# A change to a kernel

A Trainium2 kernel in Tile for eight cores. Each change is traced through the code before it is run; then its result is given, and at the end why.

## The inputs

From the reference program:

~~~python
kernel_name = 'mk_seq_preln_d1_jaxref_r4_a7e169'
~~~

The reference program's inputs, by name, type and shape, before any split over the cores:

~~~text
L0_attn_x: bfloat16 [4, 512, 512]
L0_attn_w_qkv: bfloat16 [512, 1536]
L0_attn_w_out: bfloat16 [512, 512]
L0_attn_ln_scale: bfloat16 [32]
L0_attn_ln_bias: bfloat16 [32]
L0_ffn_gate_weight: bfloat16 [16, 512]
L0_ffn_expert_bias: bfloat16 [16]
L0_ffn_gate_proj: bfloat16 [16, 256, 512]
L0_ffn_up_proj: bfloat16 [16, 256, 512]
L0_ffn_down_proj: bfloat16 [16, 512, 256]
L0_ffn_shared_gate: bfloat16 [256, 512]
L0_ffn_shared_up: bfloat16 [256, 512]
L0_ffn_shared_down: bfloat16 [512, 256]
~~~

## The kernel

This version passes the check below. Lines that stand in the diff are not repeated here, as marked.

~~~python
import numpy as np
import ml_dtypes
import concourse.bass as bass
from concourse import mybir
from concourse.libnrt import (
    PhysicalAddress,
    get_dma_mask_from_physical,
    logical_to_physical_core_id,
)
F32 = mybir.dt.float32
BF16 = mybir.dt.bfloat16
ALU = mybir.AluOpType
# ... lines 13 to 43 stand in the diff
    wqkv, wout = ins["L0_attn_w_qkv"], ins["L0_attn_w_out"]
    lns, lnb = ins["L0_attn_ln_scale"], ins["L0_attn_ln_bias"]
    gw, eb = ins["L0_ffn_gate_weight"], ins["L0_ffn_expert_bias"]
    gp, up, dp = ins["L0_ffn_gate_proj"], ins["L0_ffn_up_proj"], ins["L0_ffn_down_proj"]
    sg, su, sd = ins["L0_ffn_shared_gate"], ins["L0_ffn_shared_up"], ins["L0_ffn_shared_down"]
    out = outs[0]
    V = nc.vector
    PE, SP, POOL = mybir.EngineType.PE, mybir.EngineType.SP, mybir.EngineType.Pool
# ... lines 52 to 118 stand in the diff
            V.bn_stats(out=st[:], in_=src)
            V.bn_aggr(out=mv[:], in_=st[:])
# ... lines 121 to 246 stand in the diff
            I32 = mybir.dt.int32
            V.tensor_scalar(out=v[:], in0=var, scalar1=1e-5, scalar2=None, op0=ALU.add)
            V.tensor_scalar(out=y[:].bitcast(I32), in0=v[:].bitcast(I32), scalar1=1, scalar2=-1, op0=ALU.logical_shift_right, op1=ALU.bitwise_xor)
            V.tensor_tensor(out=y[:].bitcast(I32), in0=y[:].bitcast(I32), in1=magic[:], op=ALU.add)
# ... lines 251 to 285 stand in the diff
                V.tensor_copy(out=ebf[:], in_=ebb[:])
# ... lines 287 to 292 stand in the diff
            hi = sp.tile([128, 8], F32, name="hi")
            lo = sp.tile([128, 8], F32, name="lo")
            V.tensor_tensor(out=hi[:], in0=pr[:, :, 0], in1=pr[:, :, 1], op=ALU.max)
            V.tensor_tensor(out=lo[:], in0=pr[:, :, 0], in1=pr[:, :, 1], op=ALU.min)
            s01 = sp.tile([128, 8], F32, name="s01")
            V.tensor_add(out=s01[:], in0=hi[:], in1=lo[:])
            hv = hi[:].rearrange("p (m j) -> p m j", j=2)
            sv = s01[:].rearrange("p (m j) -> p m j", j=2)
            gs = sp.tile([128, 4], F32, name="gs")
            g2 = sp.tile([128, 4], F32, name="g2")
            V.tensor_add(out=gs[:], in0=hv[:, :, 0], in1=hv[:, :, 1])
            V.tensor_tensor(out=g2[:], in0=sv[:, :, 0], in1=sv[:, :, 1], op=ALU.max)
            V.tensor_tensor(out=gs[:], in0=gs[:], in1=g2[:], op=ALU.max)
            gv = gs[:].rearrange("p (m j) -> p m j", j=2)
            gh = sp.tile([128, 2], F32, name="gh")
# ... lines 308 to 313 stand in the diff
            V.tensor_tensor(out=th2[:], in0=gl[:, 0:1], in1=gl[:, 1:2], op=ALU.max)
            V.tensor_tensor(out=th[:], in0=th[:], in1=th2[:], op=ALU.max)
            pen = sp.tile([128, 4], F32, name="pen")
            V.tensor_scalar(out=pen[:], in0=gs[:], scalar1=th[:], scalar2=None, op0=ALU.is_ge)
            V.tensor_scalar(out=pen[:], in0=pen[:], scalar1=-1.0, scalar2=1e30, op0=ALU.add, op1=ALU.mult)
            mk = sp.tile([128, 16], F32, name="mk")
            V.tensor_tensor(
                out=mk[:].rearrange("p (g i) -> p g i", i=4),
                in0=bi[:].rearrange("p (g i) -> p g i", i=4),
                in1=pen[:].unsqueeze(2).broadcast_to([128, 4, 4]),
                op=ALU.add,
            )
            t8 = sp.tile([128, 8], F32, name="t8")
            V.max(out=t8[:], in_=mk[:])
            cw = sp.tile([128, 16], F32, name="cw")
            ws = sp.tile([128, 1], F32, name="ws")
            V.scalar_tensor_tensor(out=cw[:], in0=mk[:], scalar=t8[:, 3:4], in1=sc[:], op0=ALU.is_ge, op1=ALU.mult)
# ... lines 331 to 392 stand in the diff
                    ad = PhysicalAddress.from_phys(to)
                    if r:
                        cc.remote_dma(
                            fbuf[:, r, :],
                            fo[:],
                            remote_sem=cc.sems[0],
                            pid=ad.pnc,
                            routing_id=ad.rid,
                            dma_engine_mask=get_dma_mask_from_physical(arm.pa.phys, to),
                        )
                    else:
# ... lines 404 to 439 stand in the diff
~~~

## The check

Each version is built for the chip and then run in the instruction-level simulator with its race detector on. The run must end, and the outputs must be finite and agree with the reference within bounds. A version can fail by a data race, a semaphore race, a deadlock, NaN or inf, wrong values, a read of memory that it has not written, or a refusal by the build. The simulator fills memory that was never written with NaN and refuses most reads of bytes that still belong to an earlier tile. Tile gives a tile its slot at its first write; tiles of one tag take their slots in the order in which the code first writes them, while other ready work may be reordered; a deadlock over slots is found when the kernel is built.

## Change 1, to the kernel above

~~~diff
--- before.py
+++ after.py
@@ -13,31 +13,46 @@
 ACT = mybir.ActivationFunctionType
 AX = mybir.AxisListType
 GROUPS = [list(range(8))]
-ALL3 = ("core_a", "core_b", "hbm")
+NE = 16
 def input_shard_spec():
-    return {
-        "L0_attn_x": (("core_a", "core_b"), None, None),
-        "L0_ffn_gate_proj": (ALL3, None, None),
-        "L0_ffn_up_proj": (ALL3, None, None),
-        "L0_ffn_down_proj": (ALL3, None, None),
-    }
-def _consts():
-    bf = ml_dtypes.bfloat16
+    return {"L0_attn_x": (("core_a", "core_b"), None, None)}
+def _rope():
     n, d = 512, 32
     inv = 1.0 / 10000.0 ** (np.arange(0, d, 2, dtype=np.float32) / d)
     t = np.arange(n, dtype=np.float32)[:, None] * inv[None, :].astype(np.float32)
     cos, sin = np.cos(t).T, np.sin(t).T
     c = np.tile(np.concatenate([cos, cos], 0), (4, 1))
-    s2 = np.tile(np.concatenate([sin, -sin], 0), (4, 1))
+    s = np.tile(np.concatenate([sin, -sin], 0), (4, 1))
+    return c, s
+def _consts():
+    c, s = _rope()
     p = np.arange(128)
     same = (p[:, None] // 32) == (p[None, :] // 32)
     mean = same / 32.0
     swap = (p[None, :] == ((p // 32) * 32 + (p % 32 + 16) % 32)[:, None]).astype(np.float32)
-    m1 = np.eye(128) - mean
-    m2 = swap - mean
-    ident = np.eye(128)
-    mask = (p[None, :] >= p[:, None]).astype(np.float32)
-    return np.concatenate([c, s2, m1, m2, mean, ident, mask], axis=1).astype(bf)
+    return np.concatenate([np.eye(128), c, s, np.eye(128) - mean, swap - mean, mean], axis=1).astype(ml_dtypes.bfloat16)
+def _half_consts():
+    c, s = _rope()
+    p = np.arange(128)
+    tri = (p[None, :] >= p[:, None]).astype(np.float32)
+    rows = []
+    for half in range(2):
+        parts = []
+        for P in range(2):
+            b = (2 * P + half) * 128
+            parts += [c[:, b : b + 128], s[:, b : b + 128]]
+        parts += [tri, np.zeros_like(tri)] if half == 0 else [np.ones_like(tri), tri]
+        rows.append(np.concatenate(parts, axis=1))
+    return np.stack(rows, axis=1).astype(ml_dtypes.bfloat16)
+def drive(gens, skew=1):
+    live, waiting, tick = [], list(gens), 0
+    while live or waiting:
+        if waiting and tick % skew == 0:
+            live.append(waiting.pop(0))
+        tick += 1
+        for g in list(live):
+            if next(g, "end") == "end":
+                live.remove(g)
 def kernel(tc, ins, outs):
     nc = tc.nc
     x = ins["L0_attn_x"]
@@ -52,67 +67,75 @@
     pid = nc.partition_id(engines=[SP, PE])
     half = pid % 2
     cst_d = nc.inline_tensor(_consts(), name="consts")
+    hc_d = nc.inline_tensor(_half_consts(), name="half_consts")
     with (
         tc.tile_pool(name="const", bufs=1) as cp,
         tc.tile_pool(name="big", bufs=1) as bp,
         tc.tile_pool(name="work", bufs=3) as wp,
         tc.tile_pool(name="small", bufs=2) as sp,
-        tc.tile_pool(name="psum", bufs=8, space=bass.MemoryType.PSUM) as pa,
+        tc.tile_pool(name="psum", bufs=1, space=bass.MemoryType.PSUM) as pp,
     ):
+        bufs = {"a": 4, "m": 3, "y": 1}
+        def psum(shape, dt, name, tag):
+            return pp.tile(shape, dt, name=name, tag=tag, bufs=bufs[tag])
         nc.scalar.preload_act_table_set("natural_log_exp_and_others")
-        xb = bp.tile([128, 4, 512], BF16, name="xb")
+        xb = bp.tile([128, 4, 512], BF16, name="xb", tag="w4a")
         xv = x[0, :, :].rearrange("(t p) e -> p t e", p=128)
+        cst = cp.tile([128, 2 * 512 + 4 * 128], BF16, name="cst")
+        wqk = bp.tile([128, 3, 4, 512], BF16, name="wqk", tag="w12")
+        wsrc = wqkv[:, :].rearrange("(k p) (t c) -> p k t c", p=128, t=3)
+        hc = cp.tile([128, 6, 128], BF16, name="hc")
         nc.sync.dma_start(out=xb[:, 0:2, :], in_=xv[:, 0:2, :])
-        cst = cp.tile([128, 2 * 512 + 5 * 128], BF16, name="cst")
         nc.sync.dma_start(out=cst[:], in_=cst_d[:, :])
-        cosT, sinT = cst[:, 0:512], cst[:, 512:1024]
-        m1, m2 = cst[:, 1024:1152], cst[:, 1152:1280]
-        mavg, ident, mask = cst[:, 1280:1408], cst[:, 1408:1536], cst[:, 1536:1664]
-        wq = bp.tile([128, 3, 4, 256], BF16, name="wq")
-        wsrc = wqkv[:, :].rearrange("(k p) (t s c) -> p k t s c", p=128, t=3, s=2)
-        for t in range(3):
-            nc.sync.dma_start(out=wq[:, t], in_=wsrc[:, :, t, bass.ds(half, 1), :].rearrange("p k s c -> p k (s c)"))
+        nc.sync.dma_start(out=wqk[:, 1], in_=wsrc[:, :, 1, :])
+        nc.sync.dma_start(out=hc[:].rearrange("p a c -> p (a c)"), in_=hc_d[:, :, :][:, bass.ds(half, 1), :].rearrange("p s c -> p (s c)"))
+        nc.sync.dma_start(out=wqk[:, 0], in_=wsrc[:, :, 0, :])
+        nc.sync.dma_start(out=wqk[:, 2], in_=wsrc[:, :, 2, :])
         nc.sync.dma_start(out=xb[:, 2:4, :], in_=xv[:, 2:4, :])
+        ident, cosT, sinT = cst[:, 0:128], cst[:, 128:640], cst[:, 640:1152]
+        m1, m2, mavg = cst[:, 1152:1280], cst[:, 1280:1408], cst[:, 1408:1536]
         lnp = cp.tile([128, 2], BF16, name="lnp")
         for h in range(4):
             nc.gpsimd.dma_start(out=lnp[h * 32 : (h + 1) * 32, 0:1], in_=lns[:].rearrange("(p o) -> p o", o=1))
             nc.gpsimd.dma_start(out=lnp[h * 32 : (h + 1) * 32, 1:2], in_=lnb[:].rearrange("(p o) -> p o", o=1))
         lnf = cp.tile([128, 2], F32, name="lnf")
-        ebb = cp.tile([128, 16], BF16, name="ebb")
-        nc.sync.dma_start(out=ebb[:], in_=eb[:].rearrange("(o e) -> o e", o=1).broadcast_to([128, 16]))
-        wo = bp.tile([128, 4, 512], BF16, name="wo")
-        wo_src = wout[:, :].rearrange("(s g p) e -> p s g e", s=2, p=128)
-        nc.sync.dma_start(out=wo[:, 0:2, :], in_=wo_src[:, bass.ds(half, 1), :, :].rearrange("p s g e -> p (s g) e"))
-        nc.sync.dma_start(out=wo[:, 2:4, :], in_=wo_src[:, bass.ds(1 - half, 1), :, :].rearrange("p s g e -> p (s g) e"))
-        xo = bp.tile([128, 2, 512], BF16, name="xo")
-        xo_src = x[0, :, :].rearrange("(q s p) e -> p q s e", q=2, p=128)
-        nc.sync.dma_start(out=xo[:], in_=xo_src[:, :, bass.ds(half, 1), :].rearrange("p q s e -> p q (s e)"))
         eps = cp.tile([128, 1], F32, name="eps")
         V.memset(eps[:], 1e-5)
         magic = cp.tile([128, 1], mybir.dt.int32, name="magic")
         V.memset(magic[:], 0x5F3759DF + 1)
+        va = bp.tile([128, 4, 16, 33], BF16, name="va")
+        nc.gpsimd.memset(va[:, :, :, 32:33], 1.0)
         gwT = bp.tile([128, 4, 16], BF16, name="gwT")
         sgT = bp.tile([128, 4, 256], BF16, name="sgT")
         suT = bp.tile([128, 4, 256], BF16, name="suT")
         sdT = bp.tile([128, 2, 512], BF16, name="sdT")
-        gT = bp.tile([128, 2, 4, 256], BF16, name="gT")
-        uT = bp.tile([128, 2, 4, 256], BF16, name="uT")
-        dT = bp.tile([128, 2, 2, 512], BF16, name="dT")
         nc.sync.dma_start_transpose(out=gwT[:], in_=gw[:, :])
         nc.sync.dma_start_transpose(out=sgT[:], in_=sg[:, :])
         nc.sync.dma_start_transpose(out=suT[:], in_=su[:, :])
         nc.sync.dma_start_transpose(out=sdT[:], in_=sd[:, :])
-        for e in range(2):
-            nc.sync.dma_start_transpose(out=gT[:, e], in_=gp[e, :, :])
-            nc.sync.dma_start_transpose(out=uT[:, e], in_=up[e, :, :])
-            nc.sync.dma_start_transpose(out=dT[:, e], in_=dp[e, :, :])
-        va = bp.tile([128, 4, 8, 33], BF16, name="va")
-        for t in range(4):
-            nc.gpsimd.memset(va[:, t, :, 32:33], 1.0)
-        fa = [bp.tile([128, 8, 512], BF16, name="fa0")]
-        fbs = [bp.tile([128, 8, 256], BF16, name=f"fb{i}") for i in range(2)]
-        for t_ in (fa[0], *fbs):
-            nc.gpsimd.memset(t_[:], 0.0)
+        gT, uT, dT = [], [], []
+        def load_pair(e2):
+            g_ = bp.tile([128, 4, 512], BF16, name=f"gT{e2}")
+            u_ = bp.tile([128, 4, 512], BF16, name=f"uT{e2}")
+            d_ = bp.tile([128, 2, 1024], BF16, name=f"dT{e2}")
+            pair = slice(2 * e2, 2 * e2 + 2)
+            nc.sync.dma_start_transpose(out=g_[:], in_=gp[pair, :, :].rearrange("e i h -> (e i) h"))
+            nc.sync.dma_start_transpose(out=u_[:], in_=up[pair, :, :].rearrange("e i h -> (e i) h"))
+            nc.sync.dma_start_transpose(out=d_[:], in_=dp[pair, :, :].rearrange("e h i -> (e h) i"))
+            for e in range(2):
+                gT.append(g_[:, :, e * 256 : (e + 1) * 256])
+                uT.append(u_[:, :, e * 256 : (e + 1) * 256])
+                dT.append(d_[:, :, e * 512 : (e + 1) * 512])
+        load_pair(0)
+        wo = bp.tile([128, 4, 512], BF16, name="wo", tag="w4b")
+        nc.sync.dma_start(out=wo[:], in_=wout[:, :].rearrange("(g p) e -> p g e", p=128))
+        xo = bp.tile([128, 2, 512], BF16, name="xo")
+        xo_src = x[0, :, :].rearrange("(q s p) e -> p q s e", q=2, p=128)
+        nc.sync.dma_start(out=xo[:], in_=xo_src[:, :, bass.ds(half, 1), :].rearrange("p q s e -> p q (s e)"))
+        ebb = cp.tile([128, 16], BF16, name="ebb")
+        nc.sync.dma_start(out=ebb[:], in_=eb[:].rearrange("(o e) -> o e", o=1).broadcast_to([128, 16]))
+        for e2 in range(1, NE // 2):
+            load_pair(e2)
         def stats(src):
             st = sp.tile([128, 6], F32, name="st")
             mv = sp.tile([128, 2], F32, name="mv")
@@ -121,126 +144,10 @@
             return mv
         def normalize(dst, src, mv, rstd):
             V.tensor_scalar(out=dst, in0=src, scalar1=mv[:, 0:1], scalar2=rstd[:], op0=ALU.subtract, op1=ALU.mult)
-        kT, qT, oT, x2T, xall, cwa, rsd, x2s, x2p, oPs = [], [], [], [], [], [], [], [], [], []
-        x2 = bp.tile([128, 2, 512], F32, name="x2")
-        rsd = bp.tile([128, 2, 512], F32, name="rsd")
-        def qkv(P):
-            xnT = bp.tile([128, 4, 256], BF16, name=f"xnT{P}")
-            for t in range(2):
-                mv = stats(xb[:, 2 * P + t, :])
-                rstd = sp.tile([128, 1], F32, name="rstd")
-                nc.scalar.activation(out=rstd[:], in_=mv[:, 1:2], func=ACT.Ln, bias=eps[:])
-                nc.scalar.activation(out=rstd[:], in_=rstd[:], func=ACT.Exp, scale=-0.5)
-                xn = wp.tile([128, 512], BF16, name="xn")
-                normalize(xn[:], xb[:, 2 * P + t, :], mv, rstd)
-                tp = pa.tile([128, 4, 128], BF16, name="tp", tag="a")
-                for k in range(4):
-                    nc.tensor.transpose(tp[:, k, :], xn[:, k * 128 : (k + 1) * 128], ident)
-                nc.scalar.copy(out=xnT[:, :, t * 128 : (t + 1) * 128], in_=tp[:])
-            cos_b = cosT[:, P * 256 : (P + 1) * 256].unsqueeze(1).broadcast_to([128, 2, 256])
-            sin_b = sinT[:, P * 256 : (P + 1) * 256].unsqueeze(1).broadcast_to([128, 2, 256])
-            if P == 0:
-                V.tensor_copy(out=lnf[:], in_=lnp[:])
-            for t in range(2):
-                ps = pa.tile([128, 2, 256], F32, name="ps", tag="a")
-                for g in range(2):
-                    for k in range(4):
-                        nc.tensor.matmul(ps[:, g], lhsT=wq[:, t, k, g * 128 : (g + 1) * 128], rhs=xnT[:, k, :], start=k == 0, stop=k == 3)
-                raw = wp.tile([128, 2, 256], BF16, name="raw")
-                nc.scalar.copy(out=raw[:], in_=ps[:])
-                t1 = wp.tile([128, 2, 256], BF16, name="t1")
-                t2 = wp.tile([128, 2, 256], BF16, name="t2")
-                V.tensor_mul(out=t1[:], in0=raw[:], in1=cos_b)
-                V.tensor_mul(out=t2[:], in0=raw[:], in1=sin_b)
-                pc = pa.tile([128, 2, 256], F32, name="pc", tag="a")
-                nc.tensor.matmul(pc[:], lhsT=m1, rhs=t1[:], start=True, stop=False)
-                nc.tensor.matmul(pc[:], lhsT=m2, rhs=t2[:], start=False, stop=True)
-                sq = wp.tile([128, 2, 256], BF16, name="sq")
-                nc.scalar.activation(out=sq[:], in_=pc[:], func=ACT.Square)
-                pv = pa.tile([128, 2, 256], F32, name="pv", tag="a")
-                nc.tensor.matmul(pv[:], lhsT=mavg, rhs=sq[:], start=True, stop=True)
-                rs = wp.tile([128, 2, 256], F32, name="rs")
-                nc.scalar.activation(out=rs[:], in_=pv[:], func=ACT.Ln, bias=eps[:])
-                nc.scalar.activation(out=rs[:], in_=rs[:], func=ACT.Exp, scale=-0.5)
-                nrm = wp.tile([128, 2, 256], BF16, name="nrm")
-                V.scalar_tensor_tensor(out=nrm[:], in0=pc[:], scalar=lnf[:, 0:1], in1=rs[:], op0=ALU.mult, op1=ALU.mult)
-                fin = bp.tile([128, 2, 256], BF16, name=f"qk{t}{P}")
-                V.tensor_scalar(out=fin[:], in0=nrm[:], scalar1=lnf[:, 1:2], scalar2=None, op0=ALU.add)
-                (qT, kT)[t].append(fin)
-            for t in range(2):
-                ps = pa.tile([128, 256], F32, name="psv", tag="a")
-                for k in range(4):
-                    nc.tensor.matmul(ps[:], lhsT=xnT[:, k, t * 128 : (t + 1) * 128], rhs=wq[:, 2, k, :], start=k == 0, stop=k == 3)
-                nc.scalar.copy(out=va[:, 2 * P + t, :, 0:32], in_=ps[:].rearrange("p (h d) -> p h d", h=8))
-        def attention(P):
-            o_T = bp.tile([128, 2, 2, 128], BF16, name=f"oT{P}")
-            banks = [[(0, 0, 0), (1, 1, 256)]] if P == 0 else [[(0, 0, 0), (1, 0, 256)], [(2, 0, 0), (3, 1, 256)]]
-            for g in range(2):
-                o = pa.tile([128, 2, 4, 33], F32, name="o", tag="a")
-                for hp in range(2):
-                    av = {}
-                    for bi_, bank in enumerate(banks):
-                        tiles = [pa.tile([128, 512], F32, name="s", tag="a") for _ in range(2)]
-                        w = max(off + (2 - q0) * 128 for _, q0, off in bank)
-                        for j, q0, off in bank:
-                            for i in range(2):
-                                r = (hp * 2 + i) * 32
-                                nc.tensor.matmul(
-                                    tiles[i][:, off : off + (2 - q0) * 128],
-                                    lhsT=kT[j // 2][r : r + 32, g, (j % 2) * 128 : (j % 2) * 128 + 128],
-                                    rhs=qT[P][r : r + 32, g, q0 * 128 : 256],
-                                    start=True,
-                                    stop=True,
-                                )
-                        for i in range(2):
-                            s2 = wp.tile([128, 512], BF16, name="s2", bufs=4)
-                            nc.scalar.activation(out=s2[:, 0:w], in_=tiles[i][:, 0:w], func=ACT.Square)
-                            if bi_ == len(banks) - 1:
-                                dg = s2[:].rearrange("p (b c) -> p b c", c=256)[:, :, 0:128]
-                                V.tensor_mul(out=dg, in0=dg, in1=mask.unsqueeze(1).broadcast_to([128, 2, 128]))
-                            a = wp.tile([128, 512], BF16, name="a", bufs=6)
-                            V.tensor_mul(out=a[:, 0:w], in0=s2[:, 0:w], in1=s2[:, 0:w])
-                            for j, q0, off in bank:
-                                for qb in range(q0, 2):
-                                    av[i, qb, j] = a[:, off + (qb - q0) * 128 : off + (qb - q0) * 128 + 128]
-                    for i in range(2):
-                        h = hp * 2 + i
-                        for qb in range(2):
-                            n = 2 * P + qb
-                            for j in range(n + 1):
-                                nc.tensor.matmul(o[:, qb, h, :], lhsT=av[i, qb, j], rhs=va[:, j, g * 4 + h, :], start=j == 0, stop=j == n)
-                rec = sp.tile([128, 2, 4], F32, name="rec")
-                V.reciprocal(out=rec[:], in_=o[:, :, :, 32])
-                on = wp.tile([128, 2, 128], BF16, name="on")
-                for qb in range(2):
-                    V.tensor_mul(
-                        out=on[:, qb].rearrange("p (h d) -> p h d", h=4),
-                        in0=o[:, qb, :, 0:32],
-                        in1=rec[:, qb].unsqueeze(2).broadcast_to([128, 4, 32]),
-                    )
-                tp = pa.tile([128, 2, 128], BF16, name="tpo", tag="a")
-                for qb in range(2):
-                    nc.tensor.transpose(tp[:, qb, :], on[:, qb, :], ident)
-                V.tensor_copy(out=o_T[:, :, g, :], in_=tp[:])
-            oT.append(o_T)
-        def exchange(P):
-            oP = bp.tile([128, 2, 128], BF16, name=f"oP{P}")
-            with tc.collective(replica_groups=GROUPS, shared_outs=[oP[:]], sems=1, stream=f"pair{P}") as cc:
-                for arm in tc.SwitchCoreId([POOL], n=256):
-                    r = arm.logical % 8
-                    to = logical_to_physical_core_id(arm.logical ^ 1, arm.node_id_4, trn_type="TRN2")
-                    ad = PhysicalAddress.from_phys(to)
-                    cc.remote_dma(
-                        oP[:],
-                        oT[P][:, 1 - r % 2, :, :],
-                        remote_sem=cc.sems[0],
-                        pid=ad.pnc,
-                        routing_id=ad.rid,
-                        dma_engine_mask=get_dma_mask_from_physical(arm.pa.phys, to),
-                    )
-                cc.wait_inc(cc.sems[0], 16, acquire=[oP[:]])
-            oPs.append(oP)
-        def rsqrt(dst, var):
+        def act_rsqrt(dst, src):
+            nc.scalar.activation(out=dst, in_=src, func=ACT.Ln, bias=eps[:])
+            nc.scalar.activation(out=dst, in_=dst, func=ACT.Exp, scale=-0.5)
+        def dve_rsqrt(dst, var):
             v = sp.tile([128, 1], F32, name="nv")
             y = sp.tile([128, 1], F32, name="ny")
             b = sp.tile([128, 1], F32, name="nb")
@@ -251,35 +158,152 @@
             for it in range(3):
                 V.scalar_tensor_tensor(out=b[:], in0=y[:], scalar=v[:], in1=y[:], op0=ALU.mult, op1=ALU.mult)
                 V.tensor_scalar(out=b[:], in0=b[:], scalar1=-0.5, scalar2=1.5, op0=ALU.mult, op1=ALU.add)
-                V.tensor_mul(out=(dst if it == 2 else y)[:], in0=y[:], in1=b[:])
-        lgs = {}
-        def outproj(P):
-            ps = pa.tile([128, 512], F32, name="pso", tag="a")
-            for g in range(2):
-                nc.tensor.matmul(ps[:], lhsT=oT[P][:, bass.ds(half, 1), g, :].rearrange("p s t -> p (s t)"), rhs=wo[:, g, :], start=g == 0, stop=False)
-            for g in range(2):
-                nc.tensor.matmul(ps[:], lhsT=oPs[P][:, g, :], rhs=wo[:, 2 + g, :], start=False, stop=g == 1)
+                V.tensor_mul(out=dst if it == 2 else y[:], in0=y[:], in1=b[:])
+        xnT = [bp.tile([128, 4, 2, 128], BF16, name=f"xnT{P}") for P in range(2)]
+        kT = [bp.tile([128, 4, 256], BF16, name=f"kT{P}") for P in range(2)]
+        qT = [bp.tile([128, 4, 128], BF16, name=f"qT{P}") for P in range(2)]
+        def ln1(b, tag):
+            mv = stats(xb[:, b, :])
+            rstd = sp.tile([128, 1], F32, name="rstd")
+            act_rsqrt(rstd[:], mv[:, 1:2])
+            xn = wp.tile([128, 512], BF16, name="xn")
+            normalize(xn[:], xb[:, b, :], mv, rstd)
+            yield
+            tp = psum([128, 4, 128], BF16, "tp", tag)
+            for k in range(4):
+                nc.tensor.transpose(tp[:, k, :], xn[:, k * 128 : (k + 1) * 128], ident)
+            nc.scalar.copy(out=xnT[b // 2][:, :, b % 2, :], in_=tp[:])
+            yield
+        def rope_norm(fill, cos_b, sin_b, fin, shape, t1tag, t2tag):
+            ps = psum(shape, F32, "ps", t1tag)
+            fill(ps)
+            yield
+            raw = wp.tile(shape, BF16, name="raw")
+            nc.scalar.copy(out=raw[:], in_=ps[:])
+            t1 = wp.tile(shape, BF16, name="t1")
+            t2 = wp.tile(shape, BF16, name="t2")
+            V.tensor_mul(out=t1[:], in0=raw[:], in1=cos_b)
+            V.tensor_mul(out=t2[:], in0=raw[:], in1=sin_b)
+            yield
+            pc = psum(shape, F32, "pc", t2tag)
+            nc.tensor.matmul(pc[:], lhsT=m1, rhs=t1[:], start=True, stop=False)
+            nc.tensor.matmul(pc[:], lhsT=m2, rhs=t2[:], start=False, stop=True)
+            sq = wp.tile(shape, BF16, name="sq")
+            nc.scalar.activation(out=sq[:], in_=pc[:], func=ACT.Square)
+            yield
+            pv = psum(shape, F32, "pv", t1tag)
+            nc.tensor.matmul(pv[:], lhsT=mavg, rhs=sq[:], start=True, stop=True)
+            rs = wp.tile(shape, F32, name="rs", bufs=2)
+            act_rsqrt(rs[:], pv[:])
+            yield
+            nrm = wp.tile(shape, BF16, name="nrm")
+            V.scalar_tensor_tensor(out=nrm[:], in0=pc[:], scalar=lnf[:, 0:1], in1=rs[:], op0=ALU.mult, op1=ALU.mult)
+            V.tensor_scalar(out=fin, in0=nrm[:], scalar1=lnf[:, 1:2], scalar2=None, op0=ALU.add)
+            yield
+        def k_unit(P, gg):
+            def fill(ps):
+                for i in range(2):
+                    for k in range(4):
+                        nc.tensor.matmul(ps[:, i], lhsT=wqk[:, 1, k, (gg * 2 + i) * 128 : (gg * 2 + i + 1) * 128], rhs=xnT[P][:, k], start=k == 0, stop=k == 3)
+            cos_b = cosT[:, P * 256 : (P + 1) * 256].unsqueeze(1).broadcast_to([128, 2, 256])
+            sin_b = sinT[:, P * 256 : (P + 1) * 256].unsqueeze(1).broadcast_to([128, 2, 256])
+            return rope_norm(fill, cos_b, sin_b, kT[P][:, gg * 2 : gg * 2 + 2, :], [128, 2, 256], "m", "a")
+        def q_unit(P):
+            def fill(ps):
+                for g in range(4):
+                    for k in range(4):
+                        nc.tensor.matmul(
+                            ps[:, g],
+                            lhsT=wqk[:, 0, k, g * 128 : (g + 1) * 128],
+                            rhs=xnT[P][:, k, bass.ds(half, 1), :].rearrange("p s t -> p (s t)"),
+                            start=k == 0,
+                            stop=k == 3,
+                        )
+            cos_b = hc[:, 2 * P, :].unsqueeze(1).broadcast_to([128, 4, 128])
+            sin_b = hc[:, 2 * P + 1, :].unsqueeze(1).broadcast_to([128, 4, 128])
+            return rope_norm(fill, cos_b, sin_b, qT[P][:], [128, 4, 128], "m", "a")
+        def v_unit(b, tag):
+            ps = psum([128, 512], F32, "psv", tag)
+            for k in range(4):
+                nc.tensor.matmul(ps[:], lhsT=xnT[b // 2][:, k, b % 2, :], rhs=wqk[:, 2, k, :], start=k == 0, stop=k == 3)
+            yield
+            nc.scalar.copy(out=va[:, b, :, 0:32], in_=ps[:].rearrange("p (h d) -> p h d", h=16))
+            yield
+        oT = [bp.tile([128, 4, 128], BF16, name=f"oT{P}") for P in range(2)]
+        def attention(P, stag, otag):
+            nj = 2 * P + 2
+            nh = 2 if P == 0 else 1
+            mk = hc[:, 4:6, :].unsqueeze(1).broadcast_to([128, nh, 2, 128])
+            state = {}
+            def scores(h0):
+                s = psum([128, nh, nj, 128], F32, "s", stag)
+                for h in range(h0, h0 + nh):
+                    r, g = (h % 4) * 32, h // 4
+                    for j in range(nj):
+                        nc.tensor.matmul(
+                            s[:, h - h0, j, :],
+                            lhsT=kT[j // 2][r : r + 32, g, (j % 2) * 128 : (j % 2) * 128 + 128],
+                            rhs=qT[P][r : r + 32, g, :],
+                            start=True,
+                            stop=True,
+                        )
+                s2 = wp.tile([128, nh, nj, 128], BF16, name="s2", bufs=4)
+                nc.scalar.activation(out=s2[:], in_=s[:], func=ACT.Square)
+                dg = s2[:, :, nj - 2 : nj, :]
+                V.tensor_mul(out=dg, in0=dg, in1=mk)
+                a = wp.tile([128, nh, nj, 128], BF16, name="a", bufs=4)
+                V.tensor_mul(out=a[:], in0=s2[:], in1=s2[:])
+                return a
+            def values(h0, a):
+                for h in range(h0, h0 + nh):
+                    if h % 8 == 0:
+                        state["o"] = psum([128, 8, 33], F32, "o", otag)
+                    o = state["o"]
+                    for j in range(nj):
+                        nc.tensor.matmul(o[:, h % 8, :], lhsT=a[:, h - h0, j, :], rhs=va[:, j, h, :], start=j == 0, stop=j == nj - 1)
+                    if h % 8 == 7:
+                        rec = sp.tile([128, 8], F32, name="rec")
+                        V.reciprocal(out=rec[:], in_=o[:, :, 32])
+                        on = wp.tile([128, 8, 32], BF16, name="on")
+                        V.tensor_mul(out=on[:], in0=o[:, :, 0:32], in1=rec[:].unsqueeze(2).broadcast_to([128, 8, 32]))
+                        tp = psum([128, 2, 128], BF16, "tpo", otag)
+                        for i in range(2):
+                            nc.tensor.transpose(tp[:, i, :], on[:, i * 4 : i * 4 + 4, :].rearrange("p h d -> p (h d)"), ident)
+                        V.tensor_copy(out=oT[P][:, h // 8 * 2 : h // 8 * 2 + 2, :], in_=tp[:])
+            pend = []
+            for h0 in range(0, 16, nh):
+                pend.append((h0, scores(h0)))
+                yield
+                if len(pend) > 2:
+                    values(*pend.pop(0))
+                    yield
+            for p_ in pend:
+                values(*p_)
+                yield
+        x2 = bp.tile([128, 2, 512], F32, name="x2")
+        x2T = [bp.tile([128, 4, 128], BF16, name=f"x2T{P}") for P in range(2)]
+        cwb = [bp.tile([128, NE, 128], BF16, name="cwb0", tag="w4c"), None]
+        ebf = cp.tile([128, 16], F32, name="ebf")
+        def outproj(P, tag):
+            ps = psum([128, 512], F32, "pso", tag)
+            for g in range(4):
+                nc.tensor.matmul(ps[:], lhsT=oT[P][:, g, :], rhs=wo[:, g, :], start=g == 0, stop=g == 3)
             V.tensor_add(out=x2[:, P, :], in0=ps[:], in1=xo[:, P, :])
+            yield
             mv = stats(x2[:, P, :])
             rstd = sp.tile([128, 1], F32, name="rstd2")
-            rsqrt(rstd, mv[:, 1:2])
-            xn = wp.tile([128, 512], BF16, name="xn2")
+            (act_rsqrt if P == 0 else dve_rsqrt)(rstd[:], mv[:, 1:2])
+            yield
+            xn = wp.tile([128, 512], BF16, name="xn2", bufs=1)
             normalize(xn[:], x2[:, P, :], mv, rstd)
-            tp = pa.tile([128, 4, 128], BF16, name="tp2", tag="a")
+            yield
+            tp = psum([128, 4, 128], BF16, "tp2", tag)
             for k in range(4):
                 nc.tensor.transpose(tp[:, k, :], xn[:, k * 128 : (k + 1) * 128], ident)
-            x2t = bp.tile([128, 4, 128], BF16, name=f"x2T{P}")
-            nc.scalar.copy(out=x2t[:], in_=tp[:])
-            x2T.append(x2t)
-        def allgather(P):
-            xa = bp.tile([128, 8, 4, 128], BF16, name=f"xall{P}")
-            with tc.collective(replica_groups=GROUPS, shared_outs=[xa[:]], sems=1, stream=f"ag{P}") as cc:
-                inc = cc.remote_dma_broadcast_einops(xa[:], x2T[P][:], remote_sem=cc.sems[0], repeat="R p k t -> S p R k t")
-                cc.wait_inc(cc.sems[0], inc, acquire=[xa[:]])
-            xall.append(xa)
-        ebf = cp.tile([128, 16], F32, name="ebf")
-        def router(P):
-            lg = pa.tile([128, 16], F32, name="lg", tag="a")
+            nc.scalar.copy(out=x2T[P][:], in_=tp[:])
+            yield
+        def router(P, tag):
+            lg = psum([128, 16], F32, "lg", tag)
             for k in range(4):
                 nc.tensor.matmul(lg[:], lhsT=x2T[P][:, k, :], rhs=gwT[:, k, :], start=k == 0, stop=k == 3)
             if P == 0:
@@ -287,6 +311,7 @@
             sc = sp.tile([128, 16], F32, name="sc")
             nc.scalar.activation(out=sc[:], in_=lg[:], func=ACT.Tanh, scale=0.5)
             V.tensor_scalar(out=sc[:], in0=sc[:], scalar1=0.5, scalar2=0.5, op0=ALU.mult, op1=ALU.add)
+            yield
             bi = sp.tile([128, 16], F32, name="bi")
             V.tensor_add(out=bi[:], in0=sc[:], in1=ebf[:])
             pr = bi[:].rearrange("p (m i) -> p m i", i=2)
@@ -308,6 +333,7 @@
             gl = sp.tile([128, 2], F32, name="gl")
             V.tensor_tensor(out=gh[:], in0=gv[:, :, 0], in1=gv[:, :, 1], op=ALU.max)
             V.tensor_tensor(out=gl[:], in0=gv[:, :, 0], in1=gv[:, :, 1], op=ALU.min)
+            yield
             th = sp.tile([128, 1], F32, name="th")
             th2 = sp.tile([128, 1], F32, name="th2")
             V.tensor_tensor(out=th[:], in0=gh[:, 0:1], in1=gh[:, 1:2], op=ALU.min)
@@ -331,62 +357,51 @@
             V.tensor_reduce(out=ws[:], in_=cw[:], axis=AX.X, op=ALU.add)
             V.tensor_scalar(out=ws[:], in0=ws[:], scalar1=1e-20, scalar2=None, op0=ALU.add)
             V.reciprocal(out=ws[:], in_=ws[:])
-            cws = bp.tile([128, 8, 2], F32, name=f"cws{P}")
-            V.tensor_scalar(out=cws[:].rearrange("p r e -> p (r e)"), in0=cw[:], scalar1=ws[:], scalar2=2.5, op0=ALU.mult, op1=ALU.mult)
-            ca = bp.tile([128, 8, 2], F32, name=f"cwa{P}")
-            with tc.collective(replica_groups=GROUPS, shared_outs=[ca[:]], sems=1, stream=f"cw{P}") as cc:
-                inc = cc.remote_dma_broadcast_einops(ca[:], cws[:], remote_sem=cc.sems[0], rearrange="R p S e -> S p R e")
-                cc.wait_inc(cc.sems[0], inc, acquire=[ca[:]])
-            cwa.append(ca)
-        def glu(gw_, uw_, rhs, n, hT):
+            cwn = sp.tile([128, 16], BF16, name="cwn")
+            V.tensor_scalar(out=cwn[:], in0=cw[:], scalar1=ws[:], scalar2=2.5, op0=ALU.mult, op1=ALU.mult)
+            yield
+            if P == 1:
+                cwb[1] = bp.tile([128, NE, 128], BF16, name="cwb1", tag="w4b")
+            for q4 in range(4):
+                ps = psum([128, 4, 128], F32, "pcw", tag)
+                for i in range(4):
+                    e = q4 * 4 + i
+                    nc.tensor.matmul(ps[:, i, :], lhsT=cwn[:, e : e + 1].broadcast_to([128, 128]), rhs=ident, start=True, stop=True)
+                nc.scalar.copy(out=cwb[P][:, q4 * 4 : q4 * 4 + 4, :], in_=ps[:])
+                yield
+        def up_proj(P, e):
+            g_, u_ = (gT[e], uT[e]) if e >= 0 else (sgT, suT)
+            gu = psum([128, 2, 2, 128], F32, "gu", "m")
+            for t, w_ in enumerate((g_, u_)):
+                for m in range(2):
+                    for k in range(4):
+                        nc.tensor.matmul(gu[:, t, m, :], lhsT=w_[:, k, m * 128 : (m + 1) * 128], rhs=x2T[P][:, k, :], start=k == 0, stop=k == 3)
+            sl = wp.tile([128, 2, 128], BF16, name="sl")
+            nc.scalar.activation(out=sl[:], in_=gu[:, 0], func=ACT.Silu)
+            hT = wp.tile([128, 2, 128], BF16, name="hT", bufs=4 if P == 0 else 10, tag=f"hT{P}")
+            if e >= 0:
+                sw = wp.tile([128, 2, 128], BF16, name="sw")
+                V.tensor_mul(out=sw[:], in0=sl[:], in1=cwb[P][:, e, :].unsqueeze(1).broadcast_to([128, 2, 128]))
+                sl = sw
+            V.tensor_mul(out=hT[:], in0=gu[:, 1], in1=sl[:])
+            return hT
+        def down_proj(e, y, hT, f0, f1):
+            d_ = dT[e] if e >= 0 else sdT
             for m in range(2):
-                pg = pa.tile([128, n], F32, name="pg", tag="a")
-                pu = pa.tile([128, n], F32, name="pu", tag="a")
-                for ps, w_ in ((pg, gw_), (pu, uw_)):
-                    for k in range(4):
-                        nc.tensor.matmul(ps[:], lhsT=w_[:, k, m * 128 : (m + 1) * 128], rhs=rhs(k), start=k == 0, stop=k == 3)
-                sl = wp.tile([128, n], BF16, name="sl")
-                nc.scalar.activation(out=sl[:], in_=pg[:], func=ACT.Silu)
-                V.tensor_mul(out=hT[:, m, :], in0=pu[:], in1=sl[:])
-        def shared(P):
-            hT = wp.tile([128, 2, 128], BF16, name="hTs")
-            glu(sgT, suT, lambda k: x2T[P][:, k, :], 128, hT)
-            ps = pa.tile([128, 512], F32, name="pss", tag="a")
-            for m in range(2):
-                nc.tensor.matmul(ps[:], lhsT=hT[:, m, :], rhs=sdT[:, m, :], start=m == 0, stop=m == 1)
-            V.tensor_add(out=rsd[:, P, :], in0=ps[:], in1=x2[:, P, :])
-        def up_proj(P, c):
-            hTs = []
-            for e in range(2):
-                hT = wp.tile([128, 2, 512], BF16, name=f"hT{e}")
-                glu(gT[:, e], uT[:, e], lambda k: xall[P][:, c * 4 : c * 4 + 4, k, :], 512, hT)
-                hTs.append(hT)
-            return hTs
-        def down_proj(P, c, hTs, f0, f1, yp):
-            n = f1 - f0
-            for o in range(4):
-                ow = c * 4 + o
-                ys = []
-                for e in range(2):
-                    y = pa.tile([128, n], F32, name="y", tag="a")
-                    for m in range(2):
-                        nc.tensor.matmul(y[:], lhsT=hTs[e][:, m, o * 128 : (o + 1) * 128], rhs=dT[:, e, m, f0:f1], start=m == 0, stop=m == 1)
-                    ys.append(y)
-                y0 = wp.tile([128, n], F32, name="y0")
-                nc.scalar.activation(out=y0[:], in_=ys[0][:], func=ACT.Copy, scale=cwa[P][:, ow, 0:1])
-                V.scalar_tensor_tensor(out=yp[:, ow, :], in0=ys[1][:], scalar=cwa[P][:, ow, 1:2], in1=y0[:], op0=ALU.mult, op1=ALU.add)
-        def combine(P, f0, f1, yp, tag):
-            n = f1 - f0
-            red = bp.tile([128, n], BF16, name=f"red{tag}")
-            with tc.collective(replica_groups=GROUPS, shared_outs=[red[:]], shared_ins=[yp[:]], sems=1, stream=f"rs{tag}") as cc:
-                inc = cc.remote_dma_broadcast_einops(red[:], yp[:], remote_sem=cc.sems[0], reduce="R p S f -> S p f", op=ALU.add)
-                cc.wait_inc(cc.sems[0], inc, acquire=[red[:]], acquire_for_writing=[yp[:]])
-            return red
-        def finish(P, f0, f1, red, tag, fbuf):
-            n = f1 - f0
-            fo = bp.tile([128, n], BF16, name=f"fo{tag}")
-            V.tensor_add(out=fo[:], in0=red[:], in1=rsd[:, P, f0:f1])
-            with tc.collective(replica_groups=GROUPS, shared_outs=[fbuf[:]], sems=1, stream=f"fin{tag}") as cc:
+                nc.tensor.matmul(y[:, f0:f1], lhsT=hT[:, m, :], rhs=d_[:, m, f0:f1], start=e == -1 and m == 0, stop=e == NE - 1 and m == 1)
+        parts = [(0, 0, 512), (1, 0, 256), (1, 256, 512)]
+        fbs = [None] * 3
+        slots = ("w12", "w4a", "w4c")
+        def landing(i, fill):
+            n = parts[i][2] - parts[i][1]
+            fbs[i] = bp.tile([128, 8, n], BF16, name=f"fb{i}", tag=slots[i])
+            nc.gpsimd.tensor_copy(out=fbs[i][:].rearrange("p r (a t) -> p (r a) t", t=256), in_=fill[:].rearrange("p m t -> p (m t)").unsqueeze(1).broadcast_to([128, n // 32, 256]))
+        def finish(i, y):
+            P, f0, f1 = parts[i]
+            fbuf = fbs[i]
+            fo = bp.tile([128, f1 - f0], BF16, name=f"fo{i}")
+            V.tensor_add(out=fo[:], in0=y[:, f0:f1], in1=x2[:, P, f0:f1])
+            with tc.collective(replica_groups=GROUPS, shared_outs=[fbuf[:]], sems=1, stream=f"fin{i}") as cc:
                 for arm in tc.SwitchCoreId([POOL], n=256):
                     r = arm.logical % 8
                     to = logical_to_physical_core_id(arm.logical - r, arm.node_id_4, trn_type="TRN2")
@@ -404,36 +419,49 @@
                         cc.wait_entry_barrier(synchronizes=[])
                         cc.wait_inc(cc.sems[0], 3 * 16 + 4 * 8, acquire=[fbuf[:]])
             dst = out[:, :, :].rearrange("b (q s p) e -> q p b s e", q=2, s=2)[P][:, :, :, f0:f1]
+            got = fbuf[:].rearrange("p (b s) e -> p b s e", s=2)
             nc.sync.dma_start(out=dst[:, 0, 0:1, :].rearrange("p s e -> p (s e)"), in_=fo[:])
-            nc.sync.dma_start(out=dst[:, 0, 1:2, :].rearrange("p s e -> p (s e)"), in_=fbuf[:, 1, :])
-            for s in range(2):
-                nc.sync.dma_start(out=dst[:, 1:4, s, :], in_=fbuf[:, 2:8, :].rearrange("p (b s) e -> p b s e", s=2)[:, :, s, :])
-        qkv(0)
-        attention(0)
-        exchange(0)
-        qkv(1)
-        outproj(0)
-        allgather(0)
-        router(0)
-        attention(1)
-        exchange(1)
-        outproj(1)
-        allgather(1)
-        router(1)
-        shared(0)
-        yp0 = bp.tile([128, 8, 512], BF16, name="yp0")
-        for c in range(2):
-            hTs = up_proj(0, c)
-            down_proj(0, c, hTs, 0, 512, yp0)
-        red0 = combine(0, 0, 512, yp0, "0")
-        finish(0, 0, 512, red0, "0", fa[0])
-        hh = [up_proj(1, c) for c in range(2)]
-        reds = []
-        for i, (f0, f1) in enumerate(((0, 256), (256, 512))):
-            ypi = bp.tile([128, 8, f1 - f0], BF16, name=f"yp1{i}")
-            for c in range(2):
-                down_proj(1, c, hh[c], f0, f1, ypi)
-            if i == 0:
-                shared(1)
-            red = combine(1, f0, f1, ypi, f"1{i}")
-            finish(1, f0, f1, red, f"1{i}", fbs[i])
+            nc.sync.dma_start(out=dst[:, :, 1, :], in_=got[:, :, 1, :])
+            (nc.scalar if i == 2 else nc.sync).dma_start(out=dst[:, 1:4, 0, :], in_=got[:, 1:4, 0, :])
+        def moe0():
+            y = psum([128, 512], F32, "y", "y")
+            prev = None
+            for e in range(-1, NE):
+                hT = up_proj(0, e)
+                if e == NE - 1:
+                    landing(0, hT)
+                if prev:
+                    down_proj(*prev)
+                prev = (e, y, hT, 0, 512)
+                yield
+            down_proj(*prev)
+            for i in (1, 2):
+                landing(i, prev[2])
+            yield
+            finish(0, y)
+            yield
+        def moe1():
+            y = psum([128, 512], F32, "y", "y")
+            hs = {}
+            late = 10
+            for e in range(-1, NE):
+                hs[e] = up_proj(1, e)
+                if -1 <= e - 1 < late:
+                    down_proj(e - 1, y, hs[e - 1], 0, 512)
+                yield
+            for i in (1, 2):
+                _, f0, f1 = parts[i]
+                for e in range(late, NE):
+                    down_proj(e, y, hs[e], f0, f1)
+                finish(i, y)
+                yield
+        def chain(*gens):
+            for g in gens:
+                yield from g
+        drive([ln1(0, "a"), ln1(1, "a")])
+        V.tensor_copy(out=lnf[:], in_=lnp[:])
+        drive([k_unit(0, 0), q_unit(0), k_unit(0, 1), v_unit(0, "a"), v_unit(1, "a")])
+        drive([attention(0, "m", "a"), chain(ln1(2, "a"), ln1(3, "a"))])
+        drive([outproj(0, "a"), k_unit(1, 0), q_unit(1), k_unit(1, 1), v_unit(2, "a"), v_unit(3, "a")])
+        drive([router(0, "a"), moe0(), chain(attention(1, "a", "a"), outproj(1, "a"), router(1, "a"))], skew=2)
+        drive([moe1()])
~~~

### Trace

1. Hunks in order.
- Hunk 1: `input_shard_spec` keeps only x sharded. Constants split into `_consts` and the per-half `_half_consts`. `drive` interleaves generators.
- Hunk 2: PSUM tags a/m/y with 4/3/1 buffers. SBUF tags w4a, w12 and w4b are shared. All 16 experts load through `load_pair`.
- Hunk 3: qkv, attention, exchange and allgather give way to generators over all 16 heads, each core taking its own half of the queries. `s` is now `[128, nh, nj, 128]`.
- Hunk 4: outproj and router gain yields and tags; the cw collective becomes `cwn`, later spread into `cwb`.
- Hunk 5: glu, shared and combine give way to one accumulating bank `y`; `landing` fills `fbs`, `finish` sends.
- Hunk 6: output stores, `moe0`, `moe1` and the drives.

2. Constants. `_half_consts` stacks two `[128, 768]` arrays on axis 1, and `hc` holds 6 x 128 = 768. Slots 2P and 2P+1 carry cos and sin for block 2P+half. Slots 4 and 5 carry (tri, zeros) for half 0 and (ones, tri) for half 1. With `dg = s2[:, :, nj - 2 : nj, :]`, half 0 keeps block 2P triangularly and drops 2P+1, which is causal. `cst` is 128 + 1024 + 384 = 1536 columns and the slices match.

3. Space. PSUM is 4+3+1 = 8 banks. SBUF bytes per partition: the expert weights are 8 x 3 x 4096 = 98304. The rest of the big pool is w4a 4096, w12 12288, va 4224, gwT 128, sgT/suT/sdT 6144, w4b 4096, xo 2048, xnT 4096, kT 4096, qT 2048, oT 2048, x2 4096, x2T 2048, w4c 4096 and fo 2048, for 155904 in all. Work: xn 3072, five rope tags 15360, rs 4096, s2 and a 8192, on 1536, xn2 1024, sl and sw 3072, hT0 2048, hT1 5120, together 43520. Const is about 4832 and small about 1856. The sum is about 206100 against about 208 KiB, so it fits by over 6 KiB.

4. Do shared SBUF slots deadlock or hold stale data? `fb0` takes w12 at e = 15 of `moe0`; `wqk` was last read by `v_unit(3)` in an earlier drive. `fb1` takes w4a after `ln1(3)`, the last reader of `xb`. `fb2` takes w4c after `up_proj(0, 15)`, the last reader of `cwb0`. `cwb1` takes w4b in `router(1)`, which `chain` runs after `outproj(1)`, the last reader of `wo`. Each new first write stands after the old tile's last read in the code, which closes this.

5. Is `cwb[0]` written before it is read? With skew 2 the router runs segments at ticks 0, 1, 2, and `moe0` enters at tick 2 with e = -1, which reads no `cwb`. At tick 3 the router, first in `live`, writes experts 0–3 and then `up_proj(0, 0)` reads expert 0. At tick 4 experts 4–7 arrive while e = 1. The writer stays ahead through e = 15.

6. Operands in the router. `lhsT=cwn[:, e : e + 1].broadcast_to([128, 128])` gives out[m, n] = cwn[n, e] against the identity, which is token n's weight on every partition. A zero step in a stationary operand breaks no rule quoted for bf16.

7. Accumulation in `y`. Start is set only at e = -1, m = 0 over all 512 columns; later full-width matmuls add. In `moe1`, `-1 <= e - 1 < late` covers -1..9, and the two half-width loops cover 10..15. `finish(1, y)` reads columns 0–255 while the other half is still to come; Tile serializes two engines on one bank. hT1 has 10 slots: the e = 15 tile reuses that of e = 5, consumed at e = 6. In `gu`, each group finishes before the next group's start clears bits, so its data stay.

8. PSUM slot order. In the first unit drive, the `pc` of k_unit(0,0) and q_unit and the `psv` of block 0 hold three "a" slots; at tick 4 k_unit(0,0) reads its `pc` first, then the third `pc` and the second `psv` take slots. At most four are held. "m" tiles are read one segment later, before a fourth is needed. In the last drive attention holds `o` plus one `s`, with the router's tile, under four.

9. Landing buffers. `landing` fills them with finite hT values; the core with r = 0 overwrites rows 1–7 through the collective whose `shared_outs` is `fbuf`, and row 0 is never stored by it. `got[:, :, 1]` and `got[:, 1:4, 0]` cover r = 1..7. The sending and waiting lines and the count 3 * 16 + 4 * 8 are unchanged.

10. Scores, by hand. For P = 0, `nh = 2`, `nj = 2`. `s` is 2 x 2 x 128 fp32 = 2048 bytes, exactly one bank. For h0 = 0:
- h = 0: r = 0, j = 0 writes columns 0–127 and j = 1 writes 128–255, from partitions 0–31.
- h = 1: r = 32, j = 0 writes columns 256–383 and j = 1 writes 384–511, from partitions 32–63.

The contraction covers 32 partitions starting at r, so h = 0 sits in row tile 0 and h = 1 in row tile 32. All four outputs span 128 PSUM partitions of one bank. Does anything order the second matmul of h = 0 against the first of h = 1?

11. The Trainium skill's tensor-engine page says matmuls on distinct row groups run concurrently, starting about 4 ns apart, while 128 columns stream for over 50 ns. Its PSUM page states that different row tiles may not access one bank at the same time, that software must synchronize them, and that such writes raise the collision error at four or more columns. Disjoint columns do not help. Tile gives two TensorE instructions queue order only, and names this very case as unprotected. No semaphore or other engine's access stands between the two matmuls in `scores`.

12. The removed code had `tiles = [... for _ in range(2)]` and wrote `tiles[i]`, one bank per head and so per row tile. Merging the heads in `s` removes that separation. Middle trip h0 = 6: r = 64 and 96, same fault. Last trip h0 = 14: r = 64 and 96 again. For P = 1, `nh = 1`: one row tile per bank, with each reuse of the slot waiting for the Square that read it. That case is sound.

13. Weighing. Space, slots and the collectives close on printed lines. What this trace finds against it is the P = 0 score bank, written back to back from two row tiles with nothing ordering them, on every schedule and in all eight head pairs. It is met early, in attention(0). The forecast is a PSUM bank conflict reported as a race; the doubt is whether the detector models row tiles.

Verdict before the run: it fails with a data race (chance of passing: 24 in 100).

### Result

The version failed with a data race.

~~~text
concourse.bass_interp.WorkerRaceCondition: Worker process crashed during simulation: 1 (exit code 1), 2 (exit code 1), 3 (exit code 1), 4 (exit code 1), 5 (exit code 1), 6 (exit code 1), 7 (exit code 1), 8 (exit code 1)
Worker 1 raised bass_rust.PsumBankConflict: PSUM bank conflict (core 0): PE WRITE(s_351) and the earlier PE WRITE(s_351) both use PSUM bank 4, partitions 0-31, and nothing orders them: the earlier instruction is PE instruction #118 and engine PE is only synchronized with PE instructions through #104. PSUM collision: two Tensor Engine matmuls from different row tiles (stationary operands at SBUF partitions 0 and 32, tiling mode 32x128) write the same PSUM bank quadrant (partitions 0-127 and 0-127) without ordering. The PE array runs different row tiles of one tiling mode concurrently; on trn2 t [cut]
Prior Instruction I-353 :  PE Matmult out=[dt.float32@s_351_set+128:[[512, 128], [1, 128]]] in=[dt.bfloat16@qT0_207_set:[[512, 32], [1, 128]], dt.bfloat16@kT0_205_set+128:[[1024, 32], [1, 128]]] start_tensor_calc=True stop_tensor_calc=True tile_size=(32, 128) tile_position=(0, 0) ldweights=False  layer=timed_kernel
Current Instruction I-354 :  PE Matmult out=[dt.float32@s_351_set+256:[[512, 128], [1, 128]]] in=[dt.bfloat16@qT0_207_set+16384:[[512, 32], [1, 128]], dt.bfloat16@kT0_205_set+32768:[[1024, 32], [1, 128]]] start_tensor_calc=True stop_tensor_calc=True tile_size=(32, 128) tile_position=(32, 0) ldweights=False  layer=timed_kernel
Prior Instruction Traceback:
File "kernel.py", line 464, in kernel
drive([attention(0, "m", "a"), chain(ln1(2, "a"), ln1(3, "a"))])
File "kernel.py", line 54, in drive
if next(g, "end") == "end":
File "kernel.py", line 275, in attention
pend.append((h0, scores(h0)))
~~~

## Why change 1 failed

Another version passed the same check. Against the failing version (the hunks that bear on the fault; 3 others are left out):

~~~diff
--- before.py
+++ after.py
@@ -232,16 +232,17 @@
         oT = [bp.tile([128, 4, 128], BF16, name=f"oT{P}") for P in range(2)]
         def attention(P, stag, otag):
             nj = 2 * P + 2
-            nh = 2 if P == 0 else 1
+            sets = [[8 * o + i, 8 * o + i + 4] for o in range(2) for i in range(4)] if P == 0 else [[h] for h in range(16)]
+            nh = len(sets[0])
             mk = hc[:, 4:6, :].unsqueeze(1).broadcast_to([128, nh, 2, 128])
             state = {}
-            def scores(h0):
+            def scores(hs):
                 s = psum([128, nh, nj, 128], F32, "s", stag)
-                for h in range(h0, h0 + nh):
+                for i, h in enumerate(hs):
                     r, g = (h % 4) * 32, h // 4
                     for j in range(nj):
                         nc.tensor.matmul(
-                            s[:, h - h0, j, :],
+                            s[:, i, j, :],
                             lhsT=kT[j // 2][r : r + 32, g, (j % 2) * 128 : (j % 2) * 128 + 128],
                             rhs=qT[P][r : r + 32, g, :],
                             start=True,
@@ -254,13 +255,13 @@
                 a = wp.tile([128, nh, nj, 128], BF16, name="a", bufs=4)
                 V.tensor_mul(out=a[:], in0=s2[:], in1=s2[:])
                 return a
-            def values(h0, a):
-                for h in range(h0, h0 + nh):
+            def values(hs, a):
+                for i, h in enumerate(hs):
                     if h % 8 == 0:
                         state["o"] = psum([128, 8, 33], F32, "o", otag)
                     o = state["o"]
                     for j in range(nj):
-                        nc.tensor.matmul(o[:, h % 8, :], lhsT=a[:, h - h0, j, :], rhs=va[:, j, h, :], start=j == 0, stop=j == nj - 1)
+                        nc.tensor.matmul(o[:, h % 8, :], lhsT=a[:, i, j, :], rhs=va[:, j, h, :], start=j == 0, stop=j == nj - 1)
                     if h % 8 == 7:
                         rec = sp.tile([128, 8], F32, name="rec")
                         V.reciprocal(out=rec[:], in_=o[:, :, 32])
@@ -271,8 +272,8 @@
                             nc.tensor.transpose(tp[:, i, :], on[:, i * 4 : i * 4 + 4, :].rearrange("p h d -> p (h d)"), ident)
                         V.tensor_copy(out=oT[P][:, h // 8 * 2 : h // 8 * 2 + 2, :], in_=tp[:])
             pend = []
-            for h0 in range(0, 16, nh):
-                pend.append((h0, scores(h0)))
+            for hs in sets:
+                pend.append((hs, scores(hs)))
                 yield
                 if len(pend) > 2:
                     values(*pend.pop(0))
~~~

The fault is in `attention(0)`. For P = 0, `nh` is 2, so `scores` puts two consecutive heads into one bank-sized tile `s` (2 x 2 x 128 fp32 = 2048 bytes). With `r = (h % 4) * 32`, the heads of h0 = 0 read `kT` and `qT` at partitions 0 and 32, which are different row tiles of the PE array.

The message names the pair: I-353, `tile_position=(0, 0)`, writes `s_351_set+128` (h = 0, j = 1), and I-354, `tile_position=(32, 0)`, writes `s_351_set+256` (h = 1, j = 0). The columns are disjoint but the bank and quadrants are the same, and PE is synchronized only through #104 while the earlier write is #118.

The deciding rule stands in both the message and the Trainium skill's PSUM page: different row tiles may not write one bank at the same time, and queue order does not prevent it.

The repair's `sets` pairs `8 * o + i` with `8 * o + i + 4`. Both have the same `h % 4`, hence one row tile per bank. `values` and the `pend` loop follow the new grouping; head 0 or 8 still comes first and 7 or 15 last. This cures the overlap. The old kernel was protected by `tiles[i]`, a bank per head.

A run on the chip would fail too: the PSUM page measured error 1004 for such writes at four or more columns.

The trace in hindsight. The forecast was right. Steps 10 and 11 decided it: the row offsets 0 and 32, the shared 2048-byte bank, and queue order as the only order. The exact pair asked about in step 10, the second matmul of h = 0 against the first of h = 1, is I-353 and I-354.

Step 9 is false in "the core with r = 0 overwrites rows 1–7": the arms with r from 1 to 7 send into `fbuf[:, r, :]` on the core at `arm.logical - r`; r = 0 receives.

The result settles step 13's doubt whether the detector models row tiles. The failing run stopped in `attention(0)`, so the later `moe1`, `landing` and `finish` code was not run there. The lines of `finish` are all printed, partly in the kernel and partly in the diff.

Step 1 miscounts the hunks. The diff has eight: `allgather` is removed in the fourth, the cw collective and `glu`, `shared` and `combine` in the seventh, and the output stores and the drives stand in the eighth.

Step 8 is false in two details. `attention(1)` runs in the fifth of the six drives, not in the last, which holds `moe1` alone. Of the "m" tiles only `ps` is read one segment later; `pv`, `s` and `gu` are read in the segment that writes them. Neither detail changes the slot count.

To carry over. When a change packs several small-contraction matmuls into one PSUM tile, compute each stationary operand's start partition: outputs from different row tiles of one tiling mode need separate banks or quadrants, or an ordering between them, even at disjoint columns.
